# A change to a kernel

A Trainium2 kernel in raw Bass. Each change is traced through the code before it is run; then its result is given, and at the end why.

## The inputs

From the reference program:

~~~python
kernel_name = 'mk_cond_resid_d4_seqx_r4_c012d0'
~~~

The reference program's inputs, by name, type and shape:

~~~text
x: float32 [64, 64, 512]
itok_B_0_15: int32 [64]
itok_B_0_6: int32 [64]
itok_Bx257_0_4111: int32 [64, 257]
itok_B_37_3939: int32 [64]
itok_B_0_7: int32 [64]
fside_8xS_0: float32 [8, 64]
L0_cond_W: float32 [16, 512, 512]
L0_cond_b: float32 [16, 512]
L1_cond_W: float32 [512, 512]
L1_cond_A: float32 [8, 16, 512]
L1_cond_Bm: float32 [8, 512, 16]
L1_cond_scalings: float32 [8]
L2_cond_Wq: float32 [512, 512]
L2_cond_Wk: float32 [256, 512]
L2_cond_Wv: float32 [256, 512]
L2_cond_Wo: float32 [512, 512]
L2_cond_q_norm_scale: float32 [64]
L2_cond_k_norm_scale: float32 [64]
L2_cond_k_blocks: float32 [4112, 4, 16, 64]
L2_cond_v_blocks: float32 [4112, 4, 16, 64]
L3_cond_weights: float32 [8, 64, 64]
~~~

## The kernel

This version passes the check below. Parts that the changes do not touch are left out, as marked.

~~~python
import concourse.bass as bass
from concourse import mybir
from contextlib import ExitStack
F32 = mybir.dt.float32
F32R = mybir.dt.float32r
I32 = mybir.dt.int32
ALU = mybir.AluOpType
ACT = mybir.ActivationFunctionType
AX = mybir.AxisListType
NB, T, D = 64, 64, 512
P = 128
DC = D // P
NP = NB // 2
NE, NA, RANK, NS = 16, 8, 16, 8
H, G, HD = 8, 4, 64
GP = G // 2
BLK, NSLOT, NBLK = 16, 257, 4112
WIN = 256
NK = WIN + T
# ... lines 20 to 24 left out
PREP_STEP = NP - 22
# ... lines 26 to 28 left out
NONE = 60000
BIG = float(2.0 ** 100)
NEGLEN = WIN + WSLOT * BLK
# ... lines 32 to 40 stand in the diff
CS0 = TAB0 + 2 * 2 * 4 * 32
def build(nc, a):
    ctx = ExitStack()
    with ctx:
        def sb(name, shape, dt=F32, scope=ctx):
            return scope.enter_context(nc.sbuf_tensor(name, shape, dt))
        def sem(name):
            return ctx.enter_context(nc.semaphore(name))
        new_rows = nc.dram_tensor("new_rows", (NB * T, KVD), F32).ap()
        x2_dram = nc.dram_tensor("x2_dram", (NP, P, D), F32).ap()
        q_dram = nc.dram_tensor("q_dram", (NB, P, GP * P), F32).ap()
        writer = nc.dram_tensor("writer", (NBLK, BLK), I32).ap()
# ... lines 53 to 66 stand in the diff
        kvl_row = sb("kvl_row", [P, NB], I32)
        ad_row = sb("ad_row", [P, NB], I32)
        fcols = sb("fcols", [P, 12])
# ... lines 70 to 85 left out
        rows = [sb(f"rows{i}", [P, ROWLEN]) for i in range(2)]
# ... lines 87 to 95 left out
        kv = ring[:, :].rearrange("p (s c n) -> p s c n", s=KV_SLOTS, c=3)
# ... lines 97 to 113 left out
        with ExitStack() as first:
            w1_hi, w1_lo = (sb(n, [P, DC, D], F32R, first) for n in ("w1_hi", "w1_lo"))
            wqkv_hi, wqkv_lo = (sb(n, [P, DC, D + KVD], F32R, first) for n in ("wqkv_hi", "wqkv_lo"))
            lora_a = sb("lora_a", [P, DC, P], F32, first)
            lora_b = sb("lora_b", [P, D], F32, first)
            x1t = sb("x1t", [P, DC, P], F32, first)
# ... lines 120 to 135 stand in the diff
        sbias = sb("sbias", [P, 2, 1])
        ps = [ctx.enter_context(nc.psum_tensor(f"ps{i}", [P, 512], F32)) for i in range(8)]
        ps_l0, ps_t2, ps_t3, ps_t1, ps_q, ps_kv, ps_la, ps_l1 = ps
        ps_s, ps_kt, ps_pt, ps_pt2, ps_o, ps_x = ps[0:2], ps[2], ps[3:5], ps[5], ps[6], ps[7]
        ld_ids, ld_small, ld_w1, ld_wqkv, ld_late, ld_wo = (sem(n) for n in (
            "ld_ids", "ld_small", "ld_w1", "ld_wqkv", "ld_late", "ld_wo"))
        cols_i, win_idx_ready, win_loaded = sem("cols_i"), sem("win_idx_ready"), sem("win_loaded")
        dv = sem("dv")
        pool_set, gains_ready = sem("pool_set"), sem("gains_ready")
        runs_stored, runs_loaded, none_stored = sem("runs_stored"), sem("runs_loaded"), sem("none_stored")
        merged_ready, writer_stored, table_loaded = sem("merged_ready"), sem("writer_stored"), sem("table_loaded")
        rows_ready, idx_t, idx_ready = sem("rows_ready"), sem("idx_t"), sem("idx_ready")
        ld_in = [sem(f"ld_in{i}") for i in range(2)]
        ld_w0 = [sem(f"ld_w0{i}") for i in range(4)]
        l0_done, t1_done, la_done, h_done = sem("l0_done"), sem("t1_done"), sem("la_done"), sem("h_done")
        t2_done, qkv_done, t3_done = sem("t2_done"), sem("qkv_done"), sem("t3_done")
        x1_ready, xam_ready, x2_ready = sem("x1_ready"), sem("xam_ready"), sem("x2_ready")
        ss_ready, ab_ready = sem("ss_ready"), sem("ab_ready")
        wo_hi_ready, wo_lo_ready, othi_ready = sem("wo_hi_ready"), sem("wo_lo_ready"), sem("othi_ready")
        w_hi_ready, w1_lo_ready, wqkv_lo_ready = sem("w_hi_ready"), sem("w1_lo_ready"), sem("wqkv_lo_ready")
        x1hi_ready, x1lo_ready, x2hi_ready, x2lo_ready = (sem(n) for n in ("x1hi_ready", "x1lo_ready", "x2hi_ready", "x2lo_ready"))
        x1t_ready, qt_ready, sqv_ready = sem("x1t_ready"), sem("qt_ready"), sem("sqv_ready")
        xb_ready, tab_ready, rms_a, rms_ready = sem("xb_ready"), sem("tab_ready"), sem("rms_a"), sem("rms_ready")
        rot_sum, rot_ready = sem("rot_sum"), sem("rot_ready")
        st_x2 = [sem(f"st_x2{i}") for i in range(2)]
        st_kv = [sem(f"st_kv{i}") for i in range(2)]
        st_q = [sem(f"st_q{i}") for i in range(2)]
        ld_q = [sem(f"ld_q{i}") for i in range(4)]
        ld_pair = [sem(f"ld_pair{i}") for i in range(2)]
        g_old = [sem(f"g_old{i}") for i in range(KV_SLOTS)]
        g_new = [sem(f"g_new{i}") for i in range(KV_SLOTS)]
# ... lines 167 to 173 stand in the diff
        SMALL_DMAS = 10
        IN_DMAS = 6
        PAIR_DMAS = 5
        def loop(eng, step, slots, first, end, last):
            for n in range(first):
                step(n, n // slots, n % slots)
            with eng.Fori(first // slots, last // slots) as j:
                for s in range(slots):
                    step(j * slots + s, j, s)
            for n in range(last, end):
                step(n, n // slots, n % slots)
        def on(n, lag, count):
            return not isinstance(n, int) or 0 <= n - lag < count
        def wait(eng, semaphore, value):
            if not isinstance(value, int) or value > 0:
                eng.wait_ge(semaphore, value)
        waits_passed = {"pool": sem("pool_waits_passed"), "dve": sem("dve_waits_passed")}
# ... lines 191 to 196 left out
        def _(sp):
# ... lines 198 to 232 left out
            def phase_one(k, j, s):
                if on(k, 0, NP):
                    load_in(k, j, s)
                if on(k, 3, NP):
                    t = (s + 1) % 2
                    sp.wait_ge(x2_ready, k - 2)
                    sp.dma_start(x2_dram[bass.ds(k - 3, 1)].rearrange("o p d -> (o p) d"), x2[:, t, :]).then_inc(st_x2[t], 16)
                if on(k, 4, NP):
                    sp.wait_ge(rot_ready, k - 3)
                    sp.wait_ge(sqv_ready, k - 3)
# ... lines 243 to 250 stand in the diff
            sp.dma_start(tok_dram, tok1[0:NB, :]).then_inc(runs_stored, 16)
            sp.dma_start(blk_dram, win_f[0:NB, 1, 0:RUNS]).then_inc(runs_stored, 16)
# ... lines 253 to 255 left out
            sp.dma_start(tok_row.rearrange("p r o -> p (r o)"), tok_dram.rearrange("b n -> (b n)").partition_broadcast(P)).then_inc(
                runs_loaded, 16)
            sp.dma_start(blk_row[:, :], blk_dram.rearrange("b n -> (b n)").partition_broadcast(P)).then_inc(runs_loaded, 16)
            with sp.Fori(2, NP // 2) as j:
                for s in range(2):
                    phase_one(j * 2 + s, j, s)
            sp.wait_ge(merged_ready, 1)
            sp.dma_start(wo_stage, a["wo"]).then_inc(ld_wo, 16)
            for k in range(NP, NP + 4):
                phase_one(k, k // 2, k % 2)
            for s in range(2):
                sp.wait_ge(st_q[s], NP // 2 * 16)
                sp.wait_ge(st_x2[s], NP // 2 * 16)
            sp.wait_ge(pool_set, 3)
            def load_queries(b, s):
                wait(sp, s_done, b * G - 3 * G if not isinstance(b, int) or b >= 4 else 0)
                sp.dma_start(q_in[:, s, :, :].rearrange("p g m -> p (g m)"),
                             q_dram[bass.ds(b, 1)].rearrange("o p n -> (o p) n")).then_inc(ld_q[s], 16)
            for b in range(2):
                load_queries(b, b)
            def phase_two(b, j, s):
                if on(b, -2, NB):
                    load_queries(b + 2, (s + 2) % 4)
                if s % 2 == 0 and on(b, 6, NB):
                    k, t = (b // 2 if isinstance(b, int) else j * 2 + s // 2) - 3, 1 - s // 2
                    sp.wait_ge(x4_ready, k + 1)
                    sp.dma_start(a["out"][bass.ds(k, 1)].rearrange("o p d -> (o p) d"), x4[:, t, :]).then_inc(st_out[t], 16)
                if s % 2 == 0 and on(b, 2, NB):
                    k, t = (b // 2 if isinstance(b, int) else j * 2 + s // 2) - 1, 1 - s // 2
                    wait(sp, x4_ready, k - 1)
                    sp.dma_start(x2_in[:, t, :], x2_dram[bass.ds(k, 1)].rearrange("o p d -> (o p) d")).then_inc(ld_pair[t], 16)
# ... lines 287 to 299 left out
        def _(pool):
# ... lines 301 to 329 left out
            def phase_one(k, j, s):
                if on(k, 2, NP):
                    pool.wait_ge(ss_ready, k - 1)
                    nc.gpsimd.tensor_tensor(rms[:, s, :], ss[:, s, :], neg_half[:, :], ALU.pow).then_inc(rms_ready, 1)
                    pool.wait_ge(ab_ready, k - 1)
                    wait(pool, rot_ready, k - 2)
                    nc.gpsimd.tensor_tensor(rot[:, :, :], rot_a[:, :, :], rot_b[:, :, :], ALU.add).then_inc(rot_sum, 1)
                    pool.wait_ge(rot_sum, k - 1)
                    pool.wait_ge(rms_ready, k - 1)
                    wait(pool, t3_done, k - 3)
                    wait(pool, st_kv[s], 16 * (j - 1))
                    nc.gpsimd.tensor_tensor(q_rot[:, s, :].rearrange("p (g d) -> p g d", d=HD), rot[:, 0:8, :],
                                            rms[:, s, 0:8].unsqueeze(2).to_broadcast([P, 8, HD]), ALU.mult)
                    nc.gpsimd.tensor_tensor(kv_out[:, s, 0:256].rearrange("p (g d) -> p g d", d=HD), rot[:, 8:12, :],
                                            rms[:, s, 8:12].unsqueeze(2).to_broadcast([P, 4, HD]), ALU.mult).then_inc(rot_ready, 1)
                if on(k, -1, NP):
                    sum_x_bias(k + 1, j + s, 1 - s)
                if on(k, 0, NP):
                    wait(pool, ab_ready, k - 1)
                    nc.gpsimd.tensor_tensor(tab[:, s, :, :, :].rearrange("p w f n -> p w (f n)"),
                                            gains[:, :, :, :].rearrange("p w f n -> p w (f n)"),
                                            cs[:, s, :].unsqueeze(1).to_broadcast([P, 2, P]), ALU.mult).then_inc(tab_ready, 1)
                if isinstance(k, int) and k in SIDE:
# ... lines 353 to 366 stand in the diff
                    pool.wait_ge(pv_done, PV_INCS * (b - KV_SLOTS + 1))
# ... lines 368 to 373 stand in the diff
                                        in_offset=bass.IndirectOffsetOnAxis(ap=idx[0:OWN, b, 4:5], axis=0)).then_inc(g_new[s], 16)
                pool.wait_ge(g_old[s], 32 * (b // KV_SLOTS + 1))
                for c in range(2):
# ... lines 377 to 384 stand in the diff
                gather_new(b)
                if b + KV_AHEAD < NB:
                    gather_old(b + KV_AHEAD)
        @block.tensor
        def _(pe):
            def phase_one(k, j, s):
                r = 1 - s
                if on(k, 0, NP):
# ... lines 393 to 396 left out
                    for c in range(DC):
                        for h in range(2):
                            last = nc.tensor.matmul(ps_l0[T * h:T * h + T, :], xt[:, s, c, T * h:T * h + T],
                                                    w0[:, 2 * s + h, c * D:(c + 1) * D], start=(c == 0), stop=(c == DC - 1))
                    last.then_inc(l0_done, 1)
                if on(k, 1, NP):
                    pe.wait_ge(x2_ready, k)
                    wait(pe, x2lo_ready, k - 1)
                    for c in range(DC):
                        last = nc.tensor.transpose(ps_t2[:, c * P:(c + 1) * P], x2[:, r, c * P:(c + 1) * P], ident[:, :])
                    last.then_inc(t2_done, 1)
                if isinstance(k, int) and k == NP:
# ... lines 409 to 416 stand in the diff
                    wait(pe, qt_ready, k - 2)
                    for c in range(DC):
                        last = nc.tensor.transpose(ps_t3[:, c * P:(c + 1) * P], q_rot[:, s, c * P:(c + 1) * P], ident[:, :])
                    last.then_inc(t3_done, 1)
                if on(k, 0, NP):
# ... lines 422 to 425 left out
                    for c in range(DC):
                        last = nc.tensor.transpose(ps_t1[:, c * P:(c + 1) * P], x1[:, s, c * P:(c + 1) * P], ident[:, :])
                    last.then_inc(t1_done, 1)
                if on(k, 1, NP):
# ... lines 430 to 440 left out
                    for ps_out, n0 in ((ps_q, 0), (ps_kv, D)):
                        for c in range(DC):
                            nc.tensor.matmul(ps_out[:, :], x2t_lo[:, c, :], wqkv_hi[:, c, n0:n0 + D], start=False, stop=False)
                        for c in range(DC):
                            last = nc.tensor.matmul(ps_out[:, :], x2t_hi[:, c, :], wqkv_lo[:, c, n0:n0 + D], start=False, stop=(c == DC - 1))
                    last.then_inc(qkv_done, 1)
                if on(k, 0, NP):
                    pe.wait_ge(x1t_ready, k + 1)
                    wait(pe, xam_ready, k)
                    for c in range(DC):
                        last = nc.tensor.matmul(ps_la[:, 0:P], lora_a[:, c, :], x1t[:, c, :], start=(c == 0), stop=(c == DC - 1))
                    last.then_inc(la_done, 1)
# ... lines 453 to 463 left out
                    nc.tensor.matmul(ps_l1[:, :], xam[:, s, :], lora_b[:, :], start=False, stop=True).then_inc(h_done, 1)
            loop(pe, phase_one, 2, 4, NP + 2, NP)
            pe.wait_ge(idx_ready, 1)
            pe.wait_ge(x2_ready, NP)
# ... lines 468 to 482 stand in the diff
            def phase_two(b, j, s):
                r = (s - 1) % KV_SLOTS
# ... lines 485 to 487 left out
                def scores(g):
                    wait(pe, sm_ready, G * b + g - 1)
                    if g % 2 == 0:
# ... lines 491 to 522 stand in the diff
                        for n, (o_part, w_part) in enumerate(((ot_hi, wo_hi), (ot_hi, wo_lo), (ot_lo, wo_hi))):
                            last = nc.tensor.matmul(ps_x[:, :], o_part[:, pair_s, c, :], w_part[:, c, :],
                                                    start=(c == 0 and n == 0), stop=(c == DC - 1 and n == 2))
                    return last
                if on(b, 0, NB):
# ... lines 528 to 541 stand in the diff
                        pe.wait_ge(wo_hi_ready, 1)
                        pe.wait_ge(wo_lo_ready, 1)
                    wait(pe, x4_ready, pair)
                    project(range(DC // 2))
# ... lines 546 to 556 stand in the diff
                    nc.tensor.matmul(ps_x[:, :], bd[:, pair_s, :], x3[:, pair_s, :], start=True, stop=True).then_inc(l3_done, 1)
            loop(pe, phase_two, KV_SLOTS, KV_SLOTS, NB + 3, NB - KV_SLOTS)
        @block.scalar
        def _(act):
            act.wait_ge(ld_w1, 4 * 16)
            nc.scalar.activation(w1_hi[:, :, :], w1_stage, ACT.Copy).then_inc(w_hi_ready, 1)
            def phase_one(k, j, s):
                r = 1 - s
                if on(k, 1, NP):
                    act.wait_ge(t2_done, k)
                    wait(act, qkv_done, k - 1)
                    nc.scalar.activation(x2t_hi[:, :, :].rearrange("p c t -> p (c t)"), ps_t2[:, :], ACT.Copy).then_inc(x2hi_ready, 1)
                if on(k, 2, NP):
                    act.wait_ge(t3_done, k - 1)
                    wait(act, st_q[s], 16 * j - 16)
                    nc.scalar.activation(q_t[:, s, :, :, :], ps_t3[:, :].rearrange("p (c h t) -> p h c t", c=DC, h=2),
                                         ACT.Copy).then_inc(qt_ready, 1)
                if on(k, 0, NP):
                    act.wait_ge(t1_done, k + 1)
                    wait(act, h_done, k)
                    nc.scalar.activation(x1t_hi[:, :, :].rearrange("p c t -> p (c t)"), ps_t1[:, :], ACT.Copy).then_inc(x1hi_ready, 1)
                    nc.scalar.activation(x1t[:, :, :].rearrange("p c t -> p (c t)"), ps_t1[:, :], ACT.Copy).then_inc(x1t_ready, 1)
                if isinstance(k, int) and k == 0:
                    act.wait_ge(ld_wqkv, 3 * 16)
                    nc.scalar.activation(wqkv_hi[:, :, :], wqkv_stage, ACT.Copy).then_inc(w_hi_ready, 1)
                if on(k, 2, NP):
                    act.wait_ge(qt_ready, k - 1)
                    act.dma_start(q_dram[bass.ds(k * 2 - 4, 2)].rearrange("h p n -> p h n"),
                                  q_t[:, s, :, :, :].rearrange("p h c t -> p h (c t)")).then_inc(st_q[s], 16)
                if on(k, 1, NP):
                    act.wait_ge(qkv_done, k)
                    wait(act, ss_ready, k - 1)
                    nc.scalar.activation(sq[:, 0:8, :].rearrange("p g d -> p (g d)"), ps_q[:, :], ACT.Square)
                    nc.scalar.activation(sq[:, 8:12, :].rearrange("p g d -> p (g d)"), ps_kv[:, 0:256], ACT.Square)
                    wait(act, st_kv[r], 16 * (j - 1 + s))
                    nc.scalar.activation(kv_out[:, r, 256:512], ps_kv[:, 256:512], ACT.Copy).then_inc(sqv_ready, 1)
            loop(act, phase_one, 2, 4, NP + 2, NP)
# ... lines 594 to 600 stand in the diff
            nc.scalar.activation(wo_hi[:, :, :], wo_stage, ACT.Copy).then_inc(wo_hi_ready, 1)
            for p in range(GP):
                copy_keys(0, 0, p)
# ... lines 604 to 627 stand in the diff
                    copy_keys(b + 1, s + 1, 1)
# ... lines 629 to 635 stand in the diff
            loop(act, phase_two, 4, 4, NB + 1, NB - 4)
        @block.vector
        def _(dve):
            chain = [0]
            def link(ins):
                chain[0] += 1
# ... lines 642 to 648 stand in the diff
            link(V.tensor_scalar(icol[:, 3:4], icol[:, 2:3], 4, None, ALU.logical_shift_right))
            link(V.tensor_scalar(icol[:, 6:7], icol[:, 0:1], 4, None, ALU.logical_shift_right))
            link(V.tensor_tensor(icol[:, 4:5], icol[:, 3:4], fcols[:, BROW:BROW + 1], ALU.add))
            V.tensor_tensor(icol[:, 5:6], icol[:, 6:7], fcols[:, BROW:BROW + 1], ALU.add).then_inc(win_idx_ready, 1)
            link(V.tensor_scalar(scol[:, 1:2], icol[:, 0:1], float(WIN), None, ALU.is_ge))
            link(V.tensor_tensor(scol[:, 2:3], scol[:, 1:2], icol[:, 1:2], ALU.mult))
            link(V.scalar_tensor_tensor(icol[:, 7:8], icol[:, 0:1], float(WIN), scol[:, 2:3], ALU.min, ALU.add))
            for n in range(BITS):
                link(V.tensor_scalar(icol[:, 8:9], icol[:, 7:8], n, 1, ALU.logical_shift_right, ALU.bitwise_and))
                link(V.tensor_copy(bits[:, n:n + 1], icol[:, 8:9]))
            link(V.tensor_copy(scol[:, 3:4], icol[:, 1:2]))
            link(V.tensor_scalar(tmp1[:, :], mrow[:, :], scol[:, 3:4], None, ALU.subtract))
            link(V.tensor_scalar(tok1[:, :], tmp1[:, :], fcols[:, BCOL:BCOL + 1], None, ALU.add))
# ... lines 662 to 668 stand in the diff
                    link(V.tensor_scalar(gains[:, w, f, :], gain_in[:, w, 32 * half:32 * half + 32], g * sign, None, ALU.mult))
            V.tensor_copy(scol[:, 4:5], scol[:, 3:4]).then_inc(gains_ready, 1)
# ... lines 671 to 708 left out
            def shift_rows(part):
                for i in range(3 * part, 3 * part + 3):
                    n = BITS - 1 - i
                    size = NK + 2 ** n - 1
                    src, dst = rows[i % 2], rows[(i + 1) % 2]
# ... lines 714 to 727 stand in the diff
            for m in range(3):
                for part in range(MERGE_PARTS):
                    SIDE[PREP_STEP + MERGE_PARTS * m + part] = lambda m=m, part=part: merge_runs(m, part)
            def phase_one(k, j, s):
                r = 1 - s
                if on(k, 0, NP):
                    dve.wait_ge(l0_done, k + 1)
                    dve.wait_ge(xb_ready, k + 1)
                    wait(dve, t1_done, k - 1)
                    wait(dve, x2_ready, k - 1)
                    V.tensor_tensor(x1[:, s, :], ps_l0[:, :], xb[:, s, :], ALU.add).then_inc(x1_ready, 1)
                if on(k, 1, NP):
                    dve.wait_ge(x2hi_ready, k)
                    V.tensor_tensor(x2t_lo[:, :, :].rearrange("p c t -> p (c t)"), ps_t2[:, :],
                                    x2t_hi[:, :, :].rearrange("p c t -> p (c t)").bitcast(F32), ALU.subtract).then_inc(x2lo_ready, 1)
                if on(k, 0, NP):
                    dve.wait_ge(x1t_ready, k + 1)
                    V.tensor_tensor(x1t_lo[:, :, :], x1t[:, :, :], x1t_hi[:, :, :].bitcast(F32), ALU.subtract).then_inc(x1lo_ready, 1)
                if isinstance(k, int) and k in SIDE:
                    SIDE[k]()
                if on(k, 0, NP):
                    dve.wait_ge(la_done, k + 1)
                    wait(dve, h_done, k - 1)
                    V.tensor_tensor(xam[:, s, :].rearrange("p (h t) -> p h t", h=2), ps_la[:, 0:P].rearrange("p (h t) -> p h t", h=2),
                                    lora_mask[:, bass.ds(k * 2, 2)].unsqueeze(2).to_broadcast([P, 2, T]), ALU.mult).then_inc(xam_ready, 1)
                if on(k, 1, NP):
                    dve.wait_ge(sqv_ready, k)
                    wait(dve, rms_ready, k - 2)
                    V.tensor_reduce(ss[:, r, :], sq[:, :, :], AX.X, ALU.add).then_inc(rms_a, 1)
                    dve.wait_ge(rms_a, k)
                    V.tensor_scalar(ss[:, r, :], ss[:, r, :], 1.0 / HD, EPS, ALU.mult, ALU.add).then_inc(ss_ready, 1)
                    dve.wait_ge(tab_ready, k)
                    wait(dve, rot_sum, k - 1)
                    for w, src, g0, n in ((0, ps_q, 0, 8), (1, ps_kv, 8, 4)):
                        u = src[:, 0:n * HD].rearrange("p (g d) -> p g d", d=HD)
                        t = tab[:, r, w, :, :]
                        V.tensor_tensor(rot_a[:, g0:g0 + n, :], u, t[:, 0:2, :].rearrange("p f n -> p (f n)").unsqueeze(1).to_broadcast(
                            [P, n, HD]), ALU.mult)
                        V.tensor_tensor(rot_b[:, g0:g0 + n, 0:32], u[:, :, 32:64], t[:, 2, :].unsqueeze(1).to_broadcast([P, n, 32]), ALU.mult)
                        last = V.tensor_tensor(rot_b[:, g0:g0 + n, 32:64], u[:, :, 0:32], t[:, 3, :].unsqueeze(1).to_broadcast([P, n, 32]),
                                               ALU.mult)
                    last.then_inc(ab_ready, 1)
                if on(k, 0, NP):
                    dve.wait_ge(h_done, k + 1)
                    wait(dve, t2_done, k - 1)
                    wait(dve, st_x2[s], 16 * j)
                    V.tensor_tensor(x2[:, s, :], ps_l1[:, :], x1[:, s, :], ALU.add).then_inc(x2_ready, 1)
# ... lines 775 to 791 stand in the diff
                    V.tensor_tensor(ot_lo[:, t, :, T * h:T * h + T], ps_o[:, 0:2 * P].rearrange("p (c t) -> p c t", c=2 * GP),
                                    ot_hi[:, t, :, T * h:T * h + T].bitcast(F32), ALU.subtract).then_inc(ot_ready, 1)
                turn = s % 2 == 0 and on(b, 4, NB)
                pair, pair_s = (b // 2 if isinstance(b, int) else j * 2 + s // 2) - 2, s // 2
# ... lines 796 to 821 stand in the diff
                    dve.wait_ge(ld_pair[pair_s], PAIR_DMAS * 16 * j)
                    V.tensor_tensor(x3[:, pair_s, :], ps_x[:, :], x2_in[:, pair_s, :], ALU.add).then_inc(x3_ready, 1)
# ... lines 824 to 827 left out
                if turn:
# ... lines 829 to 831 left out
                    V.scalar_tensor_tensor(x4[:, pair_s, :], ps_x[:, :], sbias[:, pair_s, 0:1], x3[:, pair_s, :],
                                           ALU.add, ALU.add).then_inc(x4_ready, 1)
            loop(dve, phase_two, 4, 8, NB + 3, NB - 4)
def kernel(x, itok_B_0_15, itok_B_0_6, itok_Bx257_0_4111, itok_B_37_3939, itok_B_0_7, fside_8xS_0, L0_cond_W, L0_cond_b,
# ... lines 836 to 840 left out
    A = np.ascontiguousarray
# ... lines 842 to 850 left out
    arrays = {
# ... lines 852 to 867 left out
        "wv": A(np.asarray(L2_cond_Wv).reshape(G * HD, DC, P).transpose(2, 1, 0)),
        "wo": A(wo.reshape(P, DC, D)),
        "kvrows": A(kvrows),
        "w3": A(np.asarray(L3_cond_weights)),
        "b3": A(np.asarray(fside_8xS_0)[:, :, None]),
# ... lines 873 to 883 stand in the diff
    angle = np.arange(NSLOT * BLK, dtype=np.float32)[:, None] * inv.astype(np.float32)
    cos, sin = np.cos(angle).astype(np.float32), np.sin(angle).astype(np.float32)
    arrays.update({
        "fcols": fcols,
# ... lines 888 to 895 stand in the diff
    aps = {n: nc.dram_tensor("in_" + n, v.shape, mybir.dt.from_np(v.dtype), kind="ExternalInput").ap() for n, v in arrays.items()}
    aps["out"] = nc.dram_tensor("out", (NP, P, D), F32, kind="ExternalOutput").ap()
    build(nc, aps)
    r = run_bass_kernel_spmd(nc, [{"in_" + n: v for n, v in arrays.items()}], core_ids=[0])
    return r.results[0]["out"].reshape(NB, T, D)
~~~

## The check

Each version is built for the chip and then run in the instruction-level simulator with its race detector on. The run must end, and the outputs must be finite and agree with the reference within bounds. A version can fail by a data race, a semaphore race, a deadlock, NaN or inf, wrong values, a read of memory that it has not written, or a refusal by the build. The simulator fills memory that was never written with NaN and refuses most reads of bytes that still belong to an earlier tile.

## Change 1, to the kernel above

~~~diff
--- before.py
+++ after.py
@@ -32,9 +32,10 @@
 BITS = 9
 ROWLEN = NK + 2 ** BITS
 KV_SLOTS = 8
-KV_AHEAD = 2
-PV_INCS = 2
-OWN = T
+KV_AHEAD = 4
+KV_EARLY = 2
+PV_INCS = 1
+OWN = P
 XT0 = 4 * DC * D
 ROT0 = XT0 + 2 * DC * P
 TAB0 = ROT0 + 3 * 12 * HD
@@ -53,14 +54,13 @@
         tok_dram = nc.dram_tensor("tok_dram", (NB, RUNS * BLK), F32).ap()
         blk_dram = nc.dram_tensor("blk_dram", (NB, RUNS), F32).ap()
         ident = sb("ident", [P, P])
-        band = sb("band", [P, NK])
-        neg_iota = sb("neg_iota", [P, NK])
+        iota = sb("iota", [P, WIN])
         gains = sb("gains", [P, 2, 4, 32])
         gain_in = sb("gain_in", [P, 2, HD])
         ids_sb = sb("ids_sb", [1, 3, NB], I32)
         lora_mask = sb("lora_mask", [P, NB])
         neg_half = sb("neg_half", [P, 12])
-        thr = sb("thr", [P, NB])
+        first_key = sb("first_key", [P, NB])
         idx = sb("idx", [P, NB, 5], I32)
         scol = sb("scol", [P, 24])
         icol = sb("icol", [P, 16], I32)
@@ -120,16 +120,16 @@
             x1t_hi, x1t_lo, x2t_hi, x2t_lo = (sb(n, [P, DC, P], F32R, first) for n in ("x1t_hi", "x1t_lo", "x2t_hi", "x2t_lo"))
         q_in = sb("q_in", [P, 4, GP, P])
         wo_hi, wo_lo = (sb(n, [P, DC, D], F32R) for n in ("wo_hi", "wo_lo"))
-        kt = sb("kt", [P, 2, GP, NK])
+        kt = sb("kt", [P, 2, GP, T + NK])
         big = sb("big", [P, 2 * 2 * G * NK])
         sm = big[:, 0:2 * G * NK].rearrange("p (s g n) -> p s g n", s=2, g=G)
-        prob = big[:, 2 * G * NK:].rearrange("p (s g n) -> p s g n", s=2, g=G)
-        mask = sb("mask", [P, 2, NK])
+        prob = big[:, 2 * G * NK:].rearrange("p (s n) -> p s n", s=2)
+        mask = sb("mask", [P, 2, T + NK])
         neg_max = sb("neg_max", [P, 2, G])
         row_sum = sb("row_sum", [P, 2, G])
         recip = sb("recip", [P, 2, G])
         pt = sb("pt", [P, 2, 2, 2, P])
-        pt2 = sb("pt2", [T, 2, 2, P])
+        pt2 = sb("pt2", [P, 2, P])
         ot_hi, ot_lo = (sb(n, [P, 2, DC, P], F32R) for n in ("ot_hi", "ot_lo"))
         x2_in, x3, x4 = x_in, bias_in, x1
         bd = sb("bd", [P, 2, P])
@@ -167,7 +167,7 @@
         s_done, kt_done, pt_done, pv_done = sem("s_done"), sem("kt_done"), sem("pt_done"), sem("pv_done")
         wo_done, l3_done = sem("wo_done"), sem("l3_done")
         mask_ready, sm_ready, recip_ready = sem("mask_ready"), sem("sm_ready"), sem("recip_ready")
-        pt_ready, pt2_ready, ot_ready = sem("pt_ready"), sem("pt2_ready"), sem("ot_ready")
+        pt0_ready, pt1_ready, pt2_ready, ot_ready = sem("pt0_ready"), sem("pt1_ready"), sem("pt2_ready"), sem("ot_ready")
         x3_ready, x4_ready = sem("x3_ready"), sem("x4_ready")
         e_ready, kt_ready, prob_ready = sem("e_ready"), sem("kt_ready"), sem("prob_ready")
         st_out = [sem(f"st_out{i}") for i in range(2)]
@@ -243,8 +243,10 @@
                     sp.dma_start(new_rows[bass.ds((k - 4) * P, P), :], kv_out[:, s, :]).then_inc(st_kv[s], 16)
             for k in range(2, 4):
                 phase_one(k, k // 2, k % 2)
-            sp.dma_start(band[:, :], a["band"]).then_inc(ld_late, 16)
-            sp.dma_start(neg_iota[:, :], a["negiota"]).then_inc(ld_late, 16)
+            sp.dma_start(iota[:, :], a["iota"].partition_broadcast(P)).then_inc(ld_late, 16)
+            for s in range(2):
+                sp.dma_start(mask[:, s, 0:T], a["own"]).then_inc(ld_late, 16)
+                sp.dma_start(mask[:, s, NK:], a["own"]).then_inc(ld_late, 16)
             sp.wait_ge(pool_set, 1)
             sp.dma_start(writer.rearrange("n o -> (n o)").rearrange("(p m) -> p m", p=P), none_i[:, :]).then_inc(none_stored, 16)
             sp.wait_ge(cols_i, 1)
@@ -353,14 +355,6 @@
                     SIDE[k]()
             sum_x_bias(0, 0, 0)
             pool.wait_ge(gains_ready, 1)
-            loop(pool, phase_one, 2, 4, NP + 2, PREP_STEP)
-            pool.wait_ge(idx_ready, 1)
-            pool.wait_ge(l0_done, NP)
-            pool.wait_ge(h_done, NP)
-            pool.wait_ge(qkv_done, NP)
-            nc.gpsimd.memset(bd[:, :, :], 0.0).then_inc(pool_set, 1)
-            pool.wait_ge(rot_ready, NP)
-            pool.wait_ge(tab_ready, NP)
             def gather_old(b):
                 s = b % KV_SLOTS
                 if b >= KV_SLOTS:
@@ -368,6 +362,19 @@
                 for c in range(2):
                     pool.indirect_dma_start(out=kv[:, s, c, :], out_offset=None, in_=a["kvrows"],
                                             in_offset=bass.IndirectOffsetOnAxis(ap=idx[:, b, c:c + 1], axis=0)).then_inc(g_old[s], 16)
+            loop(pool, phase_one, 2, 4, NP + 1, PREP_STEP)
+            pool.wait_ge(idx_ready, 1)
+            pool.wait_ge(l0_done, NP)
+            for b in range(KV_EARLY):
+                gather_old(b)
+            phase_one(NP + 1, (NP + 1) // 2, (NP + 1) % 2)
+            for b in range(KV_EARLY, KV_AHEAD):
+                gather_old(b)
+            pool.wait_ge(h_done, NP)
+            pool.wait_ge(qkv_done, NP)
+            nc.gpsimd.memset(bd[:, :, :], 0.0).then_inc(pool_set, 1)
+            pool.wait_ge(rot_ready, NP)
+            pool.wait_ge(tab_ready, NP)
             def gather_new(b):
                 s = b % KV_SLOTS
                 pool.indirect_dma_start(out=kv[0:OWN, s, 2, :], out_offset=None, in_=new_rows,
@@ -377,8 +384,6 @@
                     pool.indirect_dma_start(out=kv[:, s, c, :], out_offset=None, in_=new_rows,
                                             in_offset=bass.IndirectOffsetOnAxis(ap=idx[:, b, 2 + c:3 + c], axis=0),
                                             bounds_check=NB * T - 1, oob_is_err=False).then_inc(g_new[s], 16)
-            for b in range(KV_AHEAD):
-                gather_old(b)
             for s in range(2):
                 pool.wait_ge(st_kv[s], NP // 2 * 16)
             for b in range(NB):
@@ -409,8 +414,7 @@
                     pe.wait_ge(rows_ready, 1)
                     pe.wait_ge(x1hi_ready, NP)
                     for c in range(3):
-                        n = P if c < 2 else T
-                        last = nc.tensor.transpose(ps_t1[0:n, c * P:(c + 1) * P], rows[1][:, c * P:c * P + n], ident[:, :])
+                        last = nc.tensor.transpose(ps_t1[:, c * P:(c + 1) * P], rows[1][:, c * P:(c + 1) * P], ident[:, :])
                     last.then_inc(idx_t, 1)
                 if on(k, 2, NP):
                     pe.wait_ge(rot_ready, k - 1)
@@ -468,15 +472,15 @@
             pe.wait_ge(ab_ready, NP)
             pe.wait_ge(sqv_ready, NP)
             pe.wait_ge(qt_ready, NP)
-            pe.wait_ge(ld_late, 2 * 16)
+            own_kt = ps_kt[:, 0:T + NK].rearrange("p (n t) -> p n t", t=T)[:, 0::5, :]
             def transpose_keys(b, j, s, p):
                 if p == 0:
                     pe.wait_ge(g_old[s], 32 * (j + 1))
                     pe.wait_ge(g_new[s], 48 * (j + 1))
                 wait(pe, kt_ready, 2 * b + p)
-                for c in range(3):
-                    n = P if c < 2 else T
-                    last = nc.tensor.transpose(ps_kt[:, c * P:c * P + n], kv[0:n, s, c, p * P:(p + 1) * P], ident[0:n, 0:n])
+                for c in range(2):
+                    nc.tensor.transpose(ps_kt[:, T + c * P:T + (c + 1) * P], kv[:, s, c, p * P:(p + 1) * P], ident[:, :])
+                last = nc.tensor.transpose(own_kt, kv[:, s, 2, p * P:(p + 1) * P], ident[:, :])
                 last.then_inc(kt_done, 1)
             for p in range(GP):
                 transpose_keys(0, 0, 0, p)
@@ -491,32 +495,38 @@
                         pe.wait_ge(kt_ready, 2 * b + g // 2 + 1)
                     if g == 0:
                         pe.wait_ge(ld_q[s % 4], 16 * (j * 2 + s // 4 + 1))
-                    r0 = HD * (g % 2)
-                    nc.tensor.matmul(ps_s[g % 2][:, 0:NK], q_in[r0:r0 + HD, s % 4, g // 2, :], kt[r0:r0 + HD, s % 2, g // 2, :],
+                    r0, k0 = HD * (g % 2), T * (1 - g % 2)
+                    nc.tensor.matmul(ps_s[g % 2][:, 0:NK], q_in[r0:r0 + HD, s % 4, g // 2, :], kt[r0:r0 + HD, s % 2, g // 2, k0:k0 + NK],
                                      start=True, stop=True).then_inc(s_done, 1)
-                def transpose_probs(p):
-                    pe.wait_ge(prob_ready, G * b - G + 2 * p + 2)
-                    wait(pe, pt_ready, 2 * b - 3 + p)
-                    wait(pe, pt2_ready, 2 * b - 2 + p)
-                    for q in range(2):
-                        for c in range(3):
-                            n = P if c < 2 else T
-                            dst = ps_pt[p][:, (q * 2 + c) * P:(q * 2 + c + 1) * P] if c < 2 else \
-                                ps_pt2[0:T, (p * 2 + q) * P:(p * 2 + q + 1) * P]
-                            last = nc.tensor.transpose(dst, prob[:, r % 2, 2 * p + q, c * P:c * P + n], ident[:, :])
+                def transpose_probs():
+                    for p, copied in ((0, pt0_ready), (1, pt1_ready)):
+                        pe.wait_ge(prob_ready, G * b - G + 2 * p + 2)
+                        wait(pe, copied, b - 1)
+                        for q in range(2):
+                            for c in range(2):
+                                last = nc.tensor.transpose(ps_pt[p][:, (q * 2 + c) * P:(q * 2 + c + 1) * P],
+                                                           prob[:, r % 2, (5 * p + 3 * q + c) * P:(5 * p + 3 * q + c + 1) * P], ident[:, :])
+                        last.then_inc(pt_done, 1)
+                    wait(pe, pt2_ready, b - 1)
+                    for p in range(GP):
+                        last = nc.tensor.transpose(ps_pt2[:, p * P:(p + 1) * P], prob[:, r % 2, (5 * p + 2) * P:(5 * p + 3) * P], ident[:, :])
                     last.then_inc(pt_done, 1)
-                def values(p):
-                    pe.wait_ge(pt_ready, 2 * b - 1 + p)
-                    pe.wait_ge(pt2_ready, 2 * b - 1 + p)
-                    if p == 0:
-                        wait(pe, ot_ready, b - 1)
-                    for c in range(3):
-                        n = P if c < 2 else T
+                def values():
+                    pe.wait_ge(pt0_ready, b)
+                    pe.wait_ge(pt1_ready, b)
+                    pe.wait_ge(pt2_ready, b)
+                    wait(pe, ot_ready, b - 1)
+                    for p in range(GP):
+                        for c in range(2):
+                            for q in range(2):
+                                v0 = G * HD + (2 * p + q) * HD
+                                nc.tensor.matmul(ps_o[HD * q:HD * q + HD, p * P:(p + 1) * P], kv[:, r, c, v0:v0 + HD], pt[:, p, q, c, :],
+                                                 start=(c == 0 and p == 0), stop=False, skip_group_check=True)
+                    for p in range(GP):
                         for q in range(2):
-                            rhs = pt[:, p, q, c, :] if c < 2 else pt2[:, p, q, :]
                             v0 = G * HD + (2 * p + q) * HD
-                            last = nc.tensor.matmul(ps_o[HD * q:HD * q + HD, p * P:(p + 1) * P], kv[0:n, r, c, v0:v0 + HD], rhs,
-                                                    start=(c == 0), stop=(c == 2))
+                            last = nc.tensor.matmul(ps_o[HD * q:HD * q + HD, p * P:(p + 1) * P], kv[T * q:T * q + T, r, 2, v0:v0 + HD],
+                                                    pt2[T * q:T * q + T, p, :], start=False, stop=(p == GP - 1), skip_group_check=True)
                     last.then_inc(pv_done, 1)
                 def project(chunks):
                     for c in chunks:
@@ -528,14 +538,12 @@
                     scores(0)
                     scores(1)
                 if on(b, 1, NB):
-                    transpose_probs(0)
+                    transpose_probs()
                 if on(b, 0, NB):
                     scores(2)
                     scores(3)
                 if on(b, -1, NB):
                     transpose_keys(b + 1, j + (s == KV_SLOTS - 1), (s + 1) % KV_SLOTS, 0)
-                if on(b, 1, NB):
-                    transpose_probs(1)
                 if first_half:
                     pe.wait_ge(ot_ready, 2 * pair + 2)
                     if isinstance(b, int) and b == 3:
@@ -546,11 +554,9 @@
                 if second_half:
                     project(range(DC // 2, DC)).then_inc(wo_done, 1)
                 if on(b, 1, NB):
-                    values(0)
+                    values()
                 if on(b, -1, NB):
                     transpose_keys(b + 1, j + (s == KV_SLOTS - 1), (s + 1) % KV_SLOTS, 1)
-                if on(b, 1, NB):
-                    values(1)
                 if second_half:
                     pe.wait_ge(x3_ready, pair + 1)
                     pe.wait_ge(ld_pair[pair_s], PAIR_DMAS * 16 * (j * 2 + s // 4))
@@ -594,7 +600,7 @@
             def copy_keys(b, s, p):
                 act.wait_ge(kt_done, 2 * b + p + 1)
                 wait(act, s_done, G * b - G if not isinstance(b, int) or b >= 2 else 0)
-                nc.scalar.activation(kt[:, s % 2, p, :], ps_kt[:, 0:NK], ACT.Copy).then_inc(kt_ready, 1)
+                nc.scalar.activation(kt[:, s % 2, p, :], ps_kt[:, 0:T + NK], ACT.Copy).then_inc(kt_ready, 1)
             act.wait_ge(ld_wo, 16)
             act.wait_ge(h_done, NP)
             act.wait_ge(qkv_done, NP)
@@ -604,24 +610,24 @@
             def phase_two(b, j, s):
                 def exps(g):
                     act.wait_ge(sm_ready, G * b + g + 1)
-                    wait(act, pt_done, 2 * b - 2)
-                    nc.scalar.activation(prob[:, s % 2, g, :], sm[:, s % 2, g, :], ACT.Exp, bias=neg_max[:, s % 2, g:g + 1],
+                    wait(act, pt_done, 3 * b - 3)
+                    nc.scalar.activation(prob[:, s % 2, g * NK:(g + 1) * NK], sm[:, s % 2, g, :], ACT.Exp, bias=neg_max[:, s % 2, g:g + 1],
                                          scale=-1.0, accum_out=row_sum[:, s % 2, g:g + 1]).then_inc(e_ready, 1)
-                def copy_own(p):
-                    act.wait_ge(pt_done, 2 * b - 1 + p)
-                    wait(act, pv_done, 2 * b - 3 + p)
-                    nc.scalar.activation(pt2[:, p, :, :].rearrange("p q t -> p (q t)"),
-                                         ps_pt2[0:T, p * 2 * P:(p + 1) * 2 * P], ACT.Copy).then_inc(pt2_ready, 1)
+                def copy_second():
+                    act.wait_ge(pt_done, 3 * b - 1)
+                    wait(act, pv_done, b - 1)
+                    nc.scalar.activation(pt[:, 1, :, :, :].rearrange("p q c t -> p (q c t)"), ps_pt[1][:, :], ACT.Copy).then_inc(pt1_ready, 1)
+                def copy_own():
+                    act.wait_ge(pt_done, 3 * b)
+                    nc.scalar.activation(pt2[:, :, :].rearrange("p q t -> p (q t)"), ps_pt2[:, 0:GP * P], ACT.Copy).then_inc(pt2_ready, 1)
                 if on(b, 0, NB):
                     exps(0)
                     exps(1)
                 if on(b, 1, NB):
-                    copy_own(0)
+                    copy_second()
+                    copy_own()
                 if on(b, 0, NB):
                     exps(2)
-                if on(b, 1, NB):
-                    copy_own(1)
-                if on(b, 0, NB):
                     exps(3)
                 if on(b, -1, NB):
                     copy_keys(b + 1, s + 1, 0)
@@ -629,7 +635,7 @@
                 if on(b, 1, NB):
                     pair = (b - 1) // 2 if isinstance(b, int) else j * 2 + (s - 1) // 2
                     h = (s - 1) % 2
-                    act.wait_ge(pv_done, 2 * b)
+                    act.wait_ge(pv_done, b)
                     wait(act, wo_done, pair - 1)
                     nc.scalar.activation(ot_hi[:, ((s - 1) % 4) // 2, :, T * h:T * h + T],
                                          ps_o[:, 0:2 * P].rearrange("p (c t) -> p c t", c=2 * GP), ACT.Copy).then_inc(othi_ready, 1)
@@ -642,7 +648,7 @@
                 ins.then_inc(dv, 1)
                 dve.wait_ge(dv, chain[0])
             V = nc.vector
-            BCOL, ACOL, BROW, R0 = 0, 1, 2, 3
+            BCOL, ACOL, BROW, R0, TCOL = 0, 1, 2, 3, 6
             dve.wait_ge(ld_small, SMALL_DMAS * 16)
             link(V.tensor_scalar(icol[:, 1:2], icol[:, 0:1], BLK - 1, None, ALU.bitwise_and))
             link(V.tensor_scalar(icol[:, 2:3], icol[:, 0:1], float(WIN), 0.0, ALU.subtract, ALU.max))
@@ -662,7 +668,8 @@
             link(V.scalar_tensor_tensor(tok1[:, :], tmp1[:, :], 0.0, tok1[:, :], ALU.is_ge, ALU.mult))
             link(V.scalar_tensor_tensor(tok1[:, :], tmp1[:, :], float(T - 1), tok1[:, :], ALU.is_le, ALU.mult))
             link(V.tensor_scalar(lora_mask[:, :], ad_row[:, :], fcols[:, ACOL:ACOL + 1], scol[:, 0:1], ALU.is_equal, ALU.mult))
-            link(V.tensor_scalar(thr[:, :], kvl_row[:, :], -BIG, BIG * WIN, ALU.mult, ALU.add))
+            link(V.tensor_scalar(first_key[:, :], kvl_row[:, :], -1.0, float(WIN), ALU.mult, ALU.add))
+            link(V.tensor_scalar(first_key[:, :], first_key[:, :], fcols[:, TCOL:TCOL + 1], None, ALU.max))
             link(V.tensor_scalar(gain_in[:, :, :], gain_in[:, :, :], 1.0, None, ALU.add))
             for w, g in ((0, -1.0 / 16.0), (1, 1.0)):
                 for f, half, sign in ((0, 0, 1.0), (1, 1, 1.0), (2, 1, -1.0), (3, 0, 1.0)):
@@ -714,14 +721,14 @@
                     link(V.tensor_tensor(shifted[:, 0:size], src[:, 2 ** n:2 ** n + size], src[:, 0:size], ALU.subtract))
                     link(V.scalar_tensor_tensor(dst[:, 0:size], shifted[:, 0:size], bits[:, n:n + 1], src[:, 0:size], ALU.mult, ALU.add))
                 if part == 2:
+                    link(V.tensor_copy(rows[1][:, NK:NK + T], rows[1][:, WIN:NK]))
                     V.tensor_copy(scol[:, 7:8], scol[:, 3:4]).then_inc(rows_ready, 1)
             def take_indices():
                 dve.wait_ge(idx_t, 1)
                 tview = ps_t1[:, :].rearrange("p (c w b) -> p c w b", c=4, w=2)
                 for c, w, col in ((0, 0, 0), (1, 0, 1), (0, 1, 2), (1, 1, 3)):
                     V.tensor_copy(idx[:, :, col], tview[:, c, w, :])
-                V.memset(idx[T:P, :, 4], 0)
-                V.tensor_copy(idx[0:T, :, 4], tview[0:T, 2, 1, :]).then_inc(idx_ready, 1)
+                V.tensor_copy(idx[:, :, 4], tview[:, 2, 1, :]).then_inc(idx_ready, 1)
             SIDE = {2: take_tables, ROW_STEP: make_rows, NP: take_indices}
             for part in range(3):
                 SIDE[ROW_STEP + 1 + part] = lambda part=part: shift_rows(part)
@@ -775,17 +782,17 @@
             loop(dve, phase_one, 2, 4, NP + 2, PREP_STEP)
             def make_mask(b, s):
                 wait(dve, sm_ready, G * b - G)
-                V.scalar_tensor_tensor(mask[:, s % 2, :], neg_iota[:, :], thr[:, bass.ds(b, 1)], band[:, :],
-                                       ALU.add, ALU.max).then_inc(mask_ready, 1)
-            dve.wait_ge(ld_late, 2 * 16)
+                V.tensor_scalar(mask[:, s % 2, T:NK], iota[:, :], first_key[:, bass.ds(b, 1)], BIG,
+                                ALU.is_lt, ALU.mult).then_inc(mask_ready, 1)
+            dve.wait_ge(ld_late, 5 * 16)
             make_mask(0, 0)
             dve.wait_ge(wo_hi_ready, 1)
             V.tensor_tensor(wo_lo[:, :, :], wo_stage, wo_hi[:, :, :].bitcast(F32), ALU.subtract).then_inc(wo_lo_ready, 1)
             def phase_two(b, j, s):
-                def copy_probs(p):
-                    dve.wait_ge(pt_done, 2 * b - 1 + p)
-                    wait(dve, pv_done, 2 * b - 3 + p)
-                    V.tensor_copy(pt[:, p, :, :, :].rearrange("p q c t -> p (q c t)"), ps_pt[p][:, :]).then_inc(pt_ready, 1)
+                def copy_first():
+                    dve.wait_ge(pt_done, 3 * b - 2)
+                    wait(dve, pv_done, b - 1)
+                    V.tensor_copy(pt[:, 0, :, :, :].rearrange("p q c t -> p (q c t)"), ps_pt[0][:, :]).then_inc(pt0_ready, 1)
                 def split_outputs():
                     dve.wait_ge(othi_ready, b)
                     h, t = (s - 1) % 2, ((s - 1) % 4) // 2
@@ -796,26 +803,25 @@
                 def masked(g):
                     dve.wait_ge(s_done, G * b + g + 1)
                     wait_alone(dve, "dve", e_ready, G * b + g - 2 * G + 1)
-                    V.tensor_tensor_reduce(sm[:, s % 2, g, :], ps_s[g % 2][:, 0:NK], mask[:, s % 2, :], 1.0, 3.0e38,
+                    k0 = T * (1 - g % 2)
+                    V.tensor_tensor_reduce(sm[:, s % 2, g, :], ps_s[g % 2][:, 0:NK], mask[:, s % 2, k0:k0 + NK], 1.0, 3.0e38,
                                            ALU.add, ALU.min, accum_out=neg_max[:, s % 2, g:g + 1]).then_inc(sm_ready, 1)
                 if on(b, 0, NB):
                     dve.wait_ge(mask_ready, b + 1)
                     masked(0)
                     masked(1)
                 if on(b, 1, NB):
-                    copy_probs(0)
+                    copy_first()
                 if on(b, 0, NB):
                     masked(2)
                     masked(3)
-                if on(b, 1, NB):
-                    copy_probs(1)
                 if on(b, 0, NB):
                     dve.wait_ge(e_ready, G * b + G)
                     wait(dve, prob_ready, G * b - G)
                     V.reciprocal(recip[:, s % 2, :], row_sum[:, s % 2, :]).then_inc(recip_ready, 1)
                     dve.wait_ge(recip_ready, b + 1)
                     for g in range(G):
-                        V.tensor_scalar(prob[:, s % 2, g, :], prob[:, s % 2, g, :], recip[:, s % 2, g:g + 1], None,
+                        V.tensor_scalar(prob[:, s % 2, g * NK:(g + 1) * NK], prob[:, s % 2, g * NK:(g + 1) * NK], recip[:, s % 2, g:g + 1], None,
                                         ALU.mult).then_inc(prob_ready, 1)
                 if turn:
                     dve.wait_ge(wo_done, pair + 1)
@@ -873,11 +879,12 @@
     }
     row = np.arange(P)
     b, half = row % NB, row // NB
-    i, t = np.arange(NK)[None, :], (row % T)[:, None]
+    i, t = np.arange(T)[None, :], (row % T)[:, None]
     fcols = np.zeros((P, 12), np.float32)
     fcols[:, 0] = T * b + 1
     fcols[:, 1] = row // RANK
     fcols[:, 2] = b * NWIN
+    fcols[:, 6] = row % T + 1
     for m in range(3):
         fcols[:, 3 + m] = RUNS * b + 2 * m + half
     inv = np.float32(1.0) / np.float32(10000.0) ** (np.arange(HD // 2, dtype=np.float32) / np.float32(HD // 2))
@@ -888,8 +895,8 @@
         "mrow": A(np.broadcast_to(np.arange(RUNS * BLK, dtype=np.float32), (P, RUNS * BLK))),
         "runrow": A(np.broadcast_to(np.arange(NRUN, dtype=np.float32), (P, NRUN))),
         "ident": np.eye(P, dtype=np.float32),
-        "band": np.where((i > t) & (i <= WIN + t), 0.0, BIG).astype(np.float32),
-        "negiota": A(np.broadcast_to(-BIG * i, (P, NK)).astype(np.float32)),
+        "own": np.where(i <= t, 0.0, BIG).astype(np.float32),
+        "iota": np.arange(WIN, dtype=np.float32),
         "rope": A(np.concatenate([cos, cos, sin, sin], axis=1)),
     })
     nc = bacc.Bacc("TRN2", target_bir_lowering=False, num_devices=1)
~~~

### Trace

1. Hunks in order.
- Constants: `KV_AHEAD` 2→4, `KV_EARLY = 2` new, `PV_INCS` 2→1, `OWN` 64→128.
- Tensors: `band` and `neg_iota` go and `iota` [P,256] comes; `thr` becomes `first_key`.
- Second-phase tensors: `kt` and `mask` widen to 384 columns, `prob` is flattened, `pt2` becomes [P,2,P].
- Semaphores: `pt_ready` splits into `pt0_ready` and `pt1_ready`.
- SP: after `phase_one(3)` it loads `iota` and four blocks of `mask` (`own`), all on `ld_late`.
- Pool: loop end NP+1, early `gather_old`, then `phase_one(NP + 1)`.
- PE: index transpose with 128 rows, `own_kt`, per-parity `k0`, merged `transpose_probs` and `values`.
- ACT and DVE: copies regrouped, new wait counts, mask by compare, index rows duplicated.
- Host: `own`, `iota`, `fcols[:, 6]`.

2. Key layout. `own_kt` views columns 0..383 as six blocks of 64 and takes blocks 0 and 5, so the own keys stand at 0..63 and 320..383, and the window at 64..319. An even g has k0=64 (window, own); an odd g has k0=0 (own, window). Both are 320 wide and the masks take the same slices.

Probabilities: head 2p+q starts at 320(2p+q). For p=0 the window chunks are 0,1 and 3,4 (`5 * p + 3 * q + c`). Chunk 2 holds q=0's own keys in its first half and q=1's in its second. p=1 adds 5 chunks. This agrees with `pt2[T * q:T * q + T, p, :]` and with `kv[T * q:...]`. The duplicate own rows come from `rows[1][:, NK:NK + T]`, written before `rows_ready`, and all 128 rows of `idx[..., 4]` are filled.

3. `values` accumulation. For each q the first matmul (p=0, c=0) has `start`. The Trainium skill's PSUM page says the clear covers the bank on the quadrants written. q=0 writes partitions 0..63 and q=1 writes 64..127, so neither clears the other. Columns of p=1 then find clear bits and overwrite at c=0. Own-key matmuls in different row tiles write different quadrants. The numbers close.

4. Counts in phase two. `pt_done` rises 3 per batch. At step b, batch b-1 is transposed: `copy_first` waits 3b-2, `copy_second` 3b-1, `copy_own` 3b. For `prob` slot reuse, `exps` at b waits 3b-3, which covers batch b-2, the last user of that slot. `pv_done` rises once per batch: the `ot_hi` copy waits b, and `gather_old(8)` waits 1. `copy_own` has no direct `pv_done` wait, but `copy_second` before it on ACT waits `pv_done` b-1. These agree.

5. Early gathers. Does a slot still hold phase-one data? A slot is 3·512 = 1536 columns. Slots 0..3 end at 6144, below `XT0` = 8192, so they overlay only w0, whose last reader is covered by `pool.wait_ge(l0_done, NP)`. Slot 4 ends at 7680. Slots 5 to 7 come after `rot_ready` and `tab_ready` NP.

Can Pool's wait on `idx_ready` block the rest? `take_indices` runs in DVE step 32 and needs PE's `idx_t` in PE step 32, which needs `x2_ready` 32 and `rows_ready`. DVE step 32 later needs `rms_ready` 30, `rot_sum` 31 and `tab_ready` 32, all given by Pool steps up to 32. No cycle is found.

6. `mask` loads: who else owns those bytes at that time? The block `with ExitStack() as first:` scopes `w1_*`, `wqkv_*`, `lora_*`, `x1t*` and `x2t_*`, and `mask` is allocated after that block ends, so its bytes come from freed space. Columns of `first`, in floats:
- w1_hi and w1_lo: 2·2048, ending at 4096.
- wqkv_hi and wqkv_lo: 2·4096, ending at 12288.
- lora_a 512, lora_b 512, x1t 512, then four of 512: ending at 15872.

The tensors after it, from the same base if space is reused as a stack:
- q_in 1024; wo_hi and wo_lo 4096, ending at 5120.
- kt 2·2·384 = 1536, ending at 6656.
- big 5120, ending at 11776.
- mask 768, spanning 11776..12543.

So `mask` lies over the last 512 columns of `wqkv_lo` and the first 256 of `lora_a`. The reuse is also visible in the guards before other late tensors: ACT waits `h_done` and `qkv_done` NP before writing `wo_hi`, and Pool waits both before the `bd` memset.

7. When do the loads run? SP issues `sp.dma_start(mask[:, s, 0:T], a["own"])` and the `NK:` block after `phase_one(3)`. That step's newest printed wait is `sp.wait_ge(x2_ready, k - 2)` = 1, which shows only pair 0's `x2` finished. Lines 198 to 232 are left out, but SP cannot be waiting there for all of phase one: the loads stand before `with sp.Fori(2, NP // 2)`, which still has to store and load for pairs 4 onward.

The blocks land at 11776..11839, 12096..12159, 12160..12223 and 12480..12543. The first three are inside `wqkv_lo`, which PE reads in every step up to NP (`x2t_lo`/`x2t_hi` matmuls, `wqkv_lo[:, c, n0:n0 + D]`). The fourth is inside `lora_a`, which PE reads for `ps_la` in every step.

No wait orders the DMA after those reads; PE goes on to read the same bytes for about 30 more pairs with nothing between. It is a write against unordered reads by another engine.

8. Was there such an access before? The removed loads went to `band` and `neg_iota`, allocated ahead of `first`, and `iota` is there too. `mask` was then written only by DVE after its phase-one loop, so the early write into late-scope bytes is new. Could the removed `ld_late` wait on PE matter? `mask` is read by DVE only, after `dve.wait_ge(ld_late, 5 * 16)`, and five DMAs are issued. That count closes; it orders the later readers of `mask`, not the earlier readers of `wqkv_lo`.

9. Remaining places. `first_key` = max(WIN−kv, t+1) with `is_lt` restores the old window condition, and `own` restores i ≤ t. `iota` is partition-broadcast from DRAM, legal for a DMA source. Space: the late scope adds 256+128−256 floats and the outer scope loses 384, so it does not grow.

10. Weighing. Masking, counts and gathers hold. The overlay in step 6 with the timing in step 7 breaks the order: DMA writes of `own` into SBUF still read by PE as `wqkv_lo` and `lora_a`. The values would also be wrong by the end, but the race detector meets the unordered accesses during phase one. The one assumption is that freed scope space is reused from its base, which the guards support. Forecast: a data race.

Verdict before the run: it fails with a data race (chance of passing: 6 in 100).

### Result

The version failed with a data race.

~~~text
RaceCondition: Single-core race (core 0)
WRITE(mask) without proper synchronization with prior op READ(wqkv_lo) which is PE instruction #69, but this WRITE is only synchronized with PE instructions through #37. The current op is SDMA packets on HWDGE queue of SP (qSPDynamicHW) engines 0,1,2,3,4,5,6,7,8,9,10,11,12,13,14,15 (#52 on engine 0).
Prior Instruction I-2819 :  PE Matmult out=[dt.float32@ps5_set:[[512, 128], [1, 512]]] in=[dt.float32r@wqkv_lo_set+3584:[[4096, 128], [1, 512]], dt.float32r@x2t_hi_set+384:[[512, 128], [1, 128]]] start_tensor_calc=False stop_tensor_calc=True tile_size=(128, 128) tile_position=(0, 0)  update:S[qkv_done]++1
Current Instruction I-352 :  SP DMACopy out=[dt.float32@mask_set:[[768, 128], [1, 64]]] in=[dt.float32@in_own_set:[[64, 128], [1, 64]]] queue=qSPDynamicHW mode=Copy oob_is_err=True cce_op=AluOpType.bypass single_packet=False ant_dge_precooked=True  update:S[ld_late]+=16
~~~

## Trying a fix

Steps 6 and 7 found this: SP's `own` load I-352 writes `mask` columns 0..63, ordered only through PE #37, over `wqkv_lo`, which PE #69 reads. All four `own` loads must follow PE's last phase-one reads; after `pool_set` 3, where `q_in` loads start, supplies that.

~~~diff
--- before.py
+++ after.py
@@ -245,7 +245,4 @@
                 phase_one(k, k // 2, k % 2)
             sp.dma_start(iota[:, :], a["iota"].partition_broadcast(P)).then_inc(ld_late, 16)
-            for s in range(2):
-                sp.dma_start(mask[:, s, 0:T], a["own"]).then_inc(ld_late, 16)
-                sp.dma_start(mask[:, s, NK:], a["own"]).then_inc(ld_late, 16)
             sp.wait_ge(pool_set, 1)
             sp.dma_start(writer.rearrange("n o -> (n o)").rearrange("(p m) -> p m", p=P), none_i[:, :]).then_inc(none_stored, 16)
@@ -270,4 +267,7 @@
                 sp.wait_ge(st_x2[s], NP // 2 * 16)
             sp.wait_ge(pool_set, 3)
+            for s in range(2):
+                sp.dma_start(mask[:, s, 0:T], a["own"]).then_inc(ld_late, 16)
+                sp.dma_start(mask[:, s, NK:], a["own"]).then_inc(ld_late, 16)
             def load_queries(b, s):
                 wait(sp, s_done, b * G - 3 * G if not isinstance(b, int) or b >= 4 else 0)
~~~

SP has then waited `rot_ready` and `x2_ready` NP, which follow `qkv_done` and `h_done` NP, so the last `wqkv_lo` and `lora_a` reads are done. `ld_late` still reaches 80. DVE's wait for it stands after its phase-one loop, and nothing SP waits for before the loads needs DVE beyond that loop, so no deadlock. The risk is a fault in phase two or the early gathers that this race hid; their counts close on paper. Chance of passing: 85 in 100.

The patched version passed the check.

The run confirms that moving the four `own` loads behind `pool_set` 3 removes the race, and that no second fault stops the check; the patched version was not run on a chip. The patch cures the fault. It gives up the loads' overlap with phase one, and DVE now waits for later transfers before `make_mask(0, 0)`. Directly after SP's `phase_one` loop to `NP + 4` would also do.

## Why change 1 failed

A buffer in reused space may be written only after the last access to the bytes that it covers of the old one has finished, a write as well as a read; here the write was not ordered after the reads by PE, which follows from the allocation in the code and from the message. Before the change DVE alone wrote `mask`, after its phase-one loop, and the early loads went to `band` and `neg_iota`, allocated ahead of `first`.

A chip would be harmed too (not run): the Trainium skill's overview page calls unsynced concurrent access a real hazard, and values of 0 or 2^100 would replace weights needed by later pairs.

The trace in hindsight. The cause was reached before the run, and steps 6 and 7 decided it.

Step 6 assumed that freed space is reused from its base. The read's offset of 3584 into `wqkv_lo`, which starts at 8192, gives 11776, the first column of `mask`, and so supports that. Step 7 argued around the left-out lines 198 to 232, and the PE position that the message gives for the write settles that doubt.

The patched version leaves the layout, the accumulation, the phase-two counts and the gathers of steps 2 to 5 as they were, and the count of five DMAs in step 8 stays too.

To carry over. When a change adds or moves earlier a write into a tensor allocated after a closed scope, add up the offsets to find which old buffers it covers, and require that the write be ordered, directly or through a chain of waits, after the last access to the bytes that it covers in each.
